# A change to a kernel

A Trainium2 kernel in raw Bass for eight cores. Each change is traced through the code before it is run; then its result is given, and at the end why.

## The inputs

From the reference program:

~~~python
kernel_name = 'mk_seq_postln_d2_jaxref_r8_812db2'
~~~

The reference program's inputs, by name, type and shape, before any split over the cores:

~~~text
L0_attn_x: float32 [4, 512, 512]
L0_attn_wq: float32 [512, 4096]
L0_attn_wk: float32 [512, 1024]
L0_attn_wv: float32 [512, 1024]
L0_attn_wo: float32 [4096, 512]
L0_ffn_w12: float32 [1024, 512]
L0_ffn_b12: float32 [1024]
L0_ffn_w3: float32 [512, 512]
L0_ffn_b3: float32 [512]
L1_attn_w_attn: float32 [512, 1536]
L1_attn_b_attn: float32 [1536]
L1_attn_w_proj: float32 [512, 512]
L1_attn_b_proj: float32 [512]
L1_ffn_w12: float32 [1024, 512]
L1_ffn_b12: float32 [1024]
L1_ffn_w3: float32 [512, 512]
L1_ffn_b3: float32 [512]
~~~

## The kernel

This version passes the check below. Parts that the changes do not touch are left out, as marked.

~~~python
import numpy as np
import concourse.bass as bass
from concourse import mybir
from contextlib import ExitStack
P = 128
CORES = 8
BATCH, SEQ, HID = 4, 512, 512
SHARE = CORES // BATCH
TT = SEQ // P
HC = HID // P
GROUPS, QH, HD = 8, 4, 128
L0_SCALE = float(HD) ** -0.5
# ... lines 13 to 24 left out
LOADS = [("kv0", "kv0", 1024), ("q0", "q0", 2048), ("kv1", "kv1", 1024), ("q1", "q1", 2048), ("o0", "o0", 2048)]
for _g in range(2, GROUPS):
    LOADS += [(f"kv{_g}", f"kv{_g % 2}", 1024), (f"q{_g}", f"q{_g % 2}", 2048),
              (f"o{_g - 1}", f"o{(_g - 1) % 2}", 2048)]
LOADS += [("up0a", "q0", 2048), ("o7", "o1", 2048), ("up0b", "q1", 2048), ("down0", "o0", 2048),
          ("key1", "kv", 2048), ("value1", "o1", 2048), ("query1", "q0", 2048), ("up1a", "q1", 2048),
          ("proj1", "o0", 2048), ("up1b", "o1", 2048), ("down1", "kv", 2048)]
SLOPES = ((2.0 ** (-2.0 ** (-(np.log2(H1) - 3)))) ** np.arange(1, H1 + 1, dtype=np.float32)).astype(np.float32)
LOAD_NO = {name: m for m, (name, _, _) in enumerate(LOADS)}
EARLY = 2
FIRST_FILL, LN_FILL = 20, 24
Q0_STAGE = ((0, 512), (1, 512), (0, 0), (1, 0))
SLOT = {name: slot for name, slot, _ in LOADS}
def build(nc, x, xT, weights, b12, b12_rows, battn, bias_rows, rope, mask0, rel, ident, headscale, out):
    f32, f32r, i32 = mybir.dt.float32, mybir.dt.float32r, mybir.dt.int32
    ALU, ACT = mybir.AluOpType, mybir.ActivationFunctionType
    ctx = ExitStack()
    with ctx:
        def sb(name, shape, dt=f32):
            return ctx.enter_context(nc.sbuf_tensor(name, shape, dt))
        def sem(name):
            return ctx.enter_context(nc.semaphore(name))
        stage = sb("stage", [P, 2, 1024])
        w_h = {s: sb(f"w{s}_h", [P, HC * 512], f32r) for s in ("q0", "q1", "o0", "o1", "kv")}
        w_l = {s: sb(f"w{s}_l", [P, HC * 512], f32r) for s in ("q0", "q1", "o0", "o1", "kv")}
        xn = sb("xn", [P, TT, HID])
        xT_h = sb("xT_h", [P, HC, SEQ], f32r)
        xT_l = sb("xT_l", [P, HC, SEQ], f32r)
        k_hl = sb("k_hl", [P, 2, 2, SEQ], f32r)
        q_hl = sb("q_hl", [P, 2, 2, SEQ], f32r)
        v_hl = sb("v_hl", [P, 2, 2, TT, P], f32r)
        with nc.sbuf_tensor("pT_hl", [P, 2, 2, 7 * P], f32r) as pT_hl:
            pass
        v_pad = sb("v_pad", [P, TT, HID // PR * 3 * D1])
        v_pad_rest = sb("v_pad_rest", [P, 2 * 2 * 7 * P - TT * HID // PR * 3 * D1])
        ring = sb("ring", [P, 4, 512])
        aT_h = sb("aT_h", [P, 4, SEQ], f32r)
        aT_l = sb("aT_l", [P, 4, SEQ], f32r)
        probs_all = sb("probs", [P, 2048])
        work = sb("work", [P, 5, 512])
        tables = sb("tables", [P, 3 * SEQ])
        rel_t = sb("rel_t", [P, ROW])
        ident_t = sb("ident_t", [P, P])
        headscale_t = sb("headscale_t", [P, CH, 2])
        bias_t = sb("bias_t", [P, HID])
        b12_t = sb("b12_t", [P, 8])
        hb12_t = sb("hb12_t", [P, 8])
        battn_t = sb("battn_t", [P, 8])
        negmax = sb("negmax", [P, 8])
        negmax1 = sb("negmax1", [P, 12])
        sums = sb("sums", [P, 8])
        recips = sb("recips", [P, 8])
# ... lines 77 to 82 stand in the diff
        q_h, q_l = q_hl[:, 0], q_hl[:, 1]
        pT_h, pT_l = pT_hl[:, 0], pT_hl[:, 1]
        x_raw = probs_all[:, :].rearrange("p (c s) -> p c s", c=HC)
        probs = probs_all[:, 0:1024].rearrange("p (a i k) -> p a i k", a=2, k=P)
        pT_raw = ring[:, :, :].rearrange("p a k -> p (a k)").rearrange("p (a j d k) -> p a j d k", a=2, d=2, k=P)
        cos_t, sin_t = tables[:, 0:SEQ], tables[:, SEQ:2 * SEQ]
        masks_t = tables[:, 2 * SEQ:2 * SEQ + 3 * P]
        older_t, same_T, older_T = (masks_t[:, a:a + P] for a in (0, P, 2 * P))
        bv_row, q_raw = tables[:, 0:HID], tuple(tables[:, a:a + OWN] for a in (HID, HID + OWN))
        recip_rows = tables[:, HID + 2 * OWN:HID + 3 * OWN].rearrange("p (i h d) -> p i h d", i=2, d=D1)
        work_all = work[:, :, :].rearrange("p a k -> p (a k)")
        probs_ring = [probs_all[:, 512 * a:512 * a + 512] for a in range(4)] + [ring[:, a, :] for a in (0, 1)]
        pT_ring = [work[:, a, :] for a in range(4)] + [ring[:, a, :] for a in (2, 3)]
        recipT, out1T = work[:, 4, 0:OWN], work[:, 4, OWN:2 * OWN]
        brows = stage[:, 0, :].rearrange("p (s f) -> p s f", s=2)
        gates = probs_all[:, :].rearrange("p (i s f) -> p i s f", i=2, s=2)
        tanhs = work_all[:, 0:2 * HID].rearrange("p (i s f) -> p i s f", i=2, s=2)
        k1_h, k1_l = (b[:, :, :, :].rearrange("p l b k -> p (l b) k") for b in (k_hl, q_hl))
        q1_h = v_hl[:, :, :, :, :].rearrange("p l b (e t) d -> p (l b) e (t d)", e=2)
        q1_l = (aT_h, aT_l)
        bank = [ctx.enter_context(nc.psum_tensor(f"bank{i}", [P, 512], f32)) for i in range(8)]
        A, S, T, O = bank[0:2], bank[2:4], bank[4:6], bank[6:8]
        S_pair = [b[:, :].rearrange("p (i d k) -> p i d k", i=2, d=2) for b in S]
        SC = bank[2], bank[3], bank[0], bank[1]
        s_ident = sem("identity_loaded")
        s_zeros = sem("zeros_ready")
        s_rope = sem("rotary_loaded")
        s_mask = sem("mask_loaded")
        s_const = sem("constants_loaded")
        s_rel = sem("distances_loaded")
        s_hb = sem("halved_bias_ready")
        s_x = sem("x_loaded")
        s_xraw = [sem(f"x_transposed_loaded{c}") for c in range(HC)]
        s_x0_h = sem("x_transposed_high_done")
        s_x0 = sem("x_transposed_ready")
        s_stage = [sem(f"stage_full{i}") for i in range(2)]
        s_high = sem("weights_high_done")
        s_high0 = sem("first_weights_high_done")
        s_q0raw = [sem(f"first_query_weights_loaded{h}") for h in range(QH)]
        s_q0 = sem("first_head_query_weights_split")
        s_split = [sem(f"weights_split{i}") for i in range(2)]
        s_bias = sem("bias_row_loaded")
        s_bv = sem("value_bias_row_loaded")
        s_biased = sem("residual_biased")
        s_store = sem("out_stored")
        s_ln = sem("layernorm_done")
        s_tr = sem("xT_bank_full")
        s_tr_h = sem("xT_high_done")
        s_xT = sem("xT_ready")
        s_a = [sem(f"proj_bank_full{i}") for i in range(2)]
# ... lines 133 to 165 left out
        s_down = sem("ffn_down_bank_full")
        s_added = sem("ffn_down_added")
        s1_own = sem("own_tokens_gathered")
        s1_vproj = sem("l1_value_bank_full")
        s1_v = sem("l1_values_ready")
        s1_kproj = sem("l1_key_bank_full")
        s1_kh = sem("l1_k_high_done")
        s1_k = sem("l1_k_ready")
        s1_qproj = sem("l1_query_bank_full")
        s1_qraw = sem("l1_q_copied")
        s1_qh = sem("l1_q_high_done")
        s1_q = sem("l1_q_ready")
        s1_s = sem("l1_scores_full")
        s1_zero = sem("l1_value_gaps_zeroed")
        s1_masked = sem("l1_scores_masked")
        s1_exp = sem("l1_exp_done")
        s1_t = sem("l1_transposes_full")
        s1_pT = [sem(f"l1_pT_copied{i}") for i in range(2)]
        s1_pv = sem("l1_quad_pv_done")
        s1_recip = sem("l1_reciprocals_ready")
        s1_rows = sem("l1_reciprocal_rows_ready")
        s1_rowsT = sem("l1_reciprocal_bank_full")
        s1_recipT = sem("l1_reciprocals_transposed")
        s1_out = sem("l1_out_normalised")
        s1_aT_h = sem("l1_aT_high_done")
        s1_aT = sem("l1_aT_ready")
        s1_pr = sem("l1_proj_full")
        s_rows = sem("up_bias_rows_loaded")
        s2_tr = sem("own_xT_bank_full")
        s2_tr_h = sem("own_xT_high_done")
        s2_xT = sem("own_xT_ready")
        s2_up = sem("own_up_bank_full")
        s2_add = sem("own_up_biased")
        s2_tanh = sem("own_tanh_done")
        s2_g = sem("own_gated")
        s2_gtr = sem("own_gated_bank_full")
        s2_g_h = sem("own_gated_high_done")
        s2_gT = sem("own_gated_ready")
        s2_down = sem("own_down_bank_full")
        c_dve = sem("vector_chain")
        s_seen = {e: sem(f"wait_passed_{e}") for e in ("dve", "pool")}
        N_ROPE, N_CONST = 2, 3
        LAST = GROUPS - 1
        HALF_TILES = ((0, 1), (2, 3))
        OWN_TILES = (0, 2)
        LN_TILES = (*HALF_TILES, *HALF_TILES, (0,), (2,), OWN_TILES)
        LN_DONE = (0, 2, 4, 6, 8, 9, 10)
        TRANSPOSES = ((0, (0, 1), 0), (1, (2, 3), 256), (2, (0, 1), 0), (3, (2, 3), 256))
        FFNS = ((1, 0, (0, 1)), (2, 256, (2, 3)))
        V_BANK = (0, 1, 6, 7)
# ... lines 216 to 221 stand in the diff
        def word(ap):
            return ap.bitcast(f32)
        def slot_of(name):
            slot = SLOT[name]
            return ("kv", 1024 if slot == "kv1" else 0) if slot.startswith("kv") else (slot, 0)
        def split_parts(name, i):
            key, off = slot_of(name)
            half = LOADS[LOAD_NO[name]][2] // 2
            return key, slice(off + i * half, off + (i + 1) * half), stage[:, i, 0:half]
        def stage_no(name, i):
            return LOAD_NO[name] - (LOAD_NO[name] > LOAD_NO["q0"])
        def q0_parts(h):
            i, at = Q0_STAGE[h]
            return slice(h * HC * P, (h + 1) * HC * P), stage[:, i, at:at + HC * P]
        def bank_uses(b, n):
            if n == 0:
                return 0
            return 3 * n - 1 if b else max(2, 3 * n - 2)
        def q_at(n, h):
            if n == 0:
                return ((1, 0), (0, 0), (1, 1), (0, 1))[h]
            return ((1, 0), (1, 1), (0, 2 - (n == 1)), (1, 2))[h]
        def q_done(n, h):
            b, use = q_at(n, h)
            return bank_uses(b, n) + use + 1
        def v_done(n):
            return bank_uses(0, n) + 1 + (n > 1)
        T_USE = (0, 2, 3, 4)
        def t_at(n, h):
            u = 5 * n + (1 if h is None else T_USE[h])
            return u % 2, u // 2
        def slope(H):
            return float(SLOPES[H])
        UNITS = 3 * H1 // 2
        QUADS, DUOS = UNITS // 4, UNITS // 2
        RING = 6
        def heads_of(u):
            quad, r = divmod(u, 4)
            c, kind = divmod(quad, 3)
            H = c * HPC + 2 * r
            if kind == 0:
                return [(H + e, 0, slice(e * XK, (e + 1) * XK)) for e in range(2)]
            return [(H + kind - 1, 1, slice(0, YK))]
        def outs_of(c):
            return (slice(0, OWN),) if c < CH - 1 else (slice(0, P), slice(P, OWN))
        def quad_of(c, i):
            return 3 * c + (2 if c < CH - 1 or i == 1 else 0)
        def out_no(c, i):
            return c + i
        block = ctx.enter_context(nc.Block())
        @block.sync
        def _(sp):
            def load_half(name, i):
                m = LOAD_NO[name]
                cols = LOADS[m][2] // 2
                after(sp, s_split[i], m)
                sp.dma_start(stage[:, i, 0:cols], weights[name][:, i * cols:(i + 1) * cols]).then_inc(s_stage[i], 16)
# ... lines 279 to 286 left out
            def load_q0(h):
                _, raw = q0_parts(h)
                sp.dma_start(raw, weights["q0"][:, h * HC * P:(h + 1) * HC * P]).then_inc(s_q0raw[h], 16)
            load_half("kv0", 0)
            for c in range(HC):
# ... lines 292 to 306 left out
            sp.dma_start(xn[:, :, :], x).then_inc(s_x, 16)
# ... lines 308 to 311 left out
            for name, _, _ in LOADS[4:LOAD_NO["value1"] + 1]:
# ... lines 313 to 321 left out
            load("down1")
            sp.wait_ge(s_split[0], len(LOADS))
            sp.dma_start(stage[:, 0, :], b12_rows).then_inc(s_rows, 16)
            for i, t in enumerate(OWN_TILES):
                sp.wait_ge(s_ln, LN_DONE[-1] + i + 1)
                sp.dma_start(out[:, i, :], xn[:, t, :]).then_inc(s_store, 16)
            sp.wait_ge(s_store, 2 * 16)
        @block.gpsimd
        def _(pool):
            highs = [0]
            def split_part(key, part, src):
                pool.sem_inc(s_seen["pool"], 1)
                for a in range(part.start, part.stop, 256):
                    piece, raw = slice(a, a + 256), src[:, a - part.start:a - part.start + 256]
                    highs[0] += 1
                    nc.gpsimd.tensor_copy(w_h[key][:, piece], raw).then_inc(s_high, 1)
                    pool.wait_ge(s_high, highs[0])
                    last = nc.gpsimd.tensor_tensor(w_l[key][:, piece], raw, word(w_h[key][:, piece]), ALU.subtract)
# ... lines 340 to 346 left out
            def add_bias(k, transposed, tiles):
                pool.wait_ge(s_bias, 16 * k + 16)
                pool.wait_ge(s_tr, transposed)
                for t in tiles:
                    nc.gpsimd.tensor_tensor(xn[:, t, :], xn[:, t, :], bias_t[:, :], ALU.add).then_inc(s_biased, 1)
            def add_own_bias(i):
# ... lines 353 to 355 left out
                nc.gpsimd.tensor_tensor(xn[:, t, :], xn[:, t, :], bias_t[:, :], ALU.add).then_inc(s_biased, 1)
# ... lines 357 to 361 left out
            for name, _, _ in LOADS[EARLY:LOAD_NO["query1"]]:
# ... lines 363 to 397 left out
            split("down1")
            for c in range(CH - 1):
# ... lines 400 to 404 left out
                nc.gpsimd.tensor_copy(aT_h[:, c, 0:OWN], out1T).then_inc(s1_aT_h, 1)
                pool.wait_ge(s1_aT_h, c + 1)
                nc.gpsimd.tensor_tensor(aT_l[:, c, 0:OWN], out1T, word(aT_h[:, c, 0:OWN]), ALU.subtract).then_inc(s1_aT, 1)
            pool.wait_ge(s_bias, 48)
            for i, t in enumerate(OWN_TILES):
                pool.wait_ge(s2_tr, 2 * i + 2)
                nc.gpsimd.tensor_tensor(xn[:, t, :], xn[:, t, :], bias_t[:, :], ALU.add).then_inc(s_biased, 1)
        def three(out_ap, ah, al, bh, bl, first=True, last=True, skip=False):
            nc.tensor.matmul(out_ap, ah, bh, start=first, stop=False, skip_group_check=skip)
            nc.tensor.matmul(out_ap, ah, bl, start=False, stop=False, skip_group_check=skip)
            return nc.tensor.matmul(out_ap, al, bh, start=False, stop=last, skip_group_check=skip)
        def project(out_ap, name, width, col, moving, each=None, chunks=range(HC)):
            key, off = slot_of(name)
            for c in chunks:
# ... lines 419 to 421 left out
                last = three(out_ap, w_h[key][:, a:a + P], w_l[key][:, a:a + P],
                             moving(xT_h, c), moving(xT_l, c), c == 0, c == HC - 1)
# ... lines 424 to 428 left out
        def down(out_ap, name, lo, chunks=range(4)):
            key, _ = slot_of(name)
            for c in chunks:
                last = three(out_ap, aT_h[:, c, lo:lo + P], aT_l[:, c, lo:lo + P],
                             w_h[key][:, c * 512:(c + 1) * 512], w_l[key][:, c * 512:(c + 1) * 512],
                             c == 0, c == 3)
            return last
        def k_bank(n):
            return O[1] if n < 2 else A[0]
        def v_bank(n):
            return O[0] if n == 0 else A[0]
        @block.tensor
        def _(pe):
# ... lines 442 to 446 left out
            def transpose_x(ev):
                ln, tiles, _ = TRANSPOSES[ev]
                after(pe, s_xT, 2 * ev)
                if ev == 0:
                    pe.wait_ge(s_pT_raw, QH * GROUPS)
                    for _ in range(LN_FILL):
                        nc.tensor.transpose(T[0][:, 0:P], ident_t[:, :], ident_t[:, :])
                for i, t in enumerate(tiles):
                    pe.wait_ge(s_ln, LN_DONE[ln] + i + 1)
                    for c in range(HC):
                        at = (c % 2) * 256 + i * P
                        last = nc.tensor.transpose(T[c // 2][:, at:at + P], xn[:, t, c * P:(c + 1) * P], ident_t[:, :])
# ... lines 459 to 465 left out
            def project_early(out_ap, name, width, moving, ev):
                w, _ = slot_of(name)
                for c in range(HC):
                    if c % 2 == 0:
                        pe.wait_ge(s_tr_h, 2 * ev + c // 2 + 1)
                    a = slice(c * width, c * width + P)
                    nc.tensor.matmul(out_ap, w_h[w][:, a], moving(xT_h, c), start=c == 0, stop=False)
                    nc.tensor.matmul(out_ap, w_l[w][:, a], moving(xT_h, c), start=False, stop=False)
                for c in range(HC):
                    xT_chunk(ev)(c)
                    nc.tensor.matmul(out_ap, w_h[w][:, c * width:c * width + P], moving(xT_l, c), start=False,
                                     stop=c == HC - 1)
            def l0_step(n):
# ... lines 479 to 490 left out
                def v(n):
# ... lines 492 to 494 left out
                    project(v_bank(n)[:, :], f"kv{n}", P, HC * P, all_tokens).then_inc(s_a[0] if n else s_kv0, 1)
                def q(n, h):
# ... lines 497 to 502 left out
                    project(A[b][:, :], f"q{n}", P, h * HC * P, all_tokens).then_inc(s_a[b], 1)
                def scores(h):
# ... lines 505 to 507 left out
                    for i in range(TT):
# ... lines 509 to 512 left out
                        last = three(S[i // 2][:, (i % 2) * 256 + lo:(i % 2) * 256 + 256],
# ... lines 514 to 541 left out
                def pv(n, h):
# ... lines 543 to 549 left out
                    for j in range(TT):
                        w = 2 * P if j < 3 else P
                        seg = slice(j * 2 * P, j * 2 * P + w)
                        last = three(O[b][:, j * P:j * P + w], v_hl[:, p, 0, j, :], v_hl[:, p, 1, j, :],
                                     pT_h[:, h % 2, seg], pT_l[:, h % 2, seg], j == 0, j == 3, skip=True)
                    last.then_inc(s_o[b], 1)
                def wo_tile(t):
# ... lines 557 to 561 left out
                    if t == 0:
                        down(O[b][:, :], f"o{n1}", 0, range(3))
                        pe.wait_ge(s_aT, 4 * n1 + 4)
                        down(O[b][:, :], f"o{n1}", 0, (3,)).then_inc(s_o[b], 1)
                    else:
                        down(O[b][:, :], f"o{n1}", t * P).then_inc(s_o[b], 1)
                def wo_last(t, chunks):
                    for c in chunks:
                        if t == 0:
                            pe.wait_ge(s_aT, 4 * n1 + c + 1)
                        last = down(bank[t][:, :], f"o{n1}", t * P, (c,))
                    if chunks[-1] == HC - 1:
# ... lines 574 to 641 left out
            def ffn_up(f, ms):
                needed, lo, _ = FFNS[f]
                def tokens(part, c):
                    return part[:, c, lo:lo + 256]
                for m in ms:
# ... lines 647 to 650 left out
                    if m == 0:
                        project_early(bank[m][:, 0:256], name, 512, tokens, needed - 1)
                    else:
                        project(bank[m][:, 0:256], name, 512, (m % 2) * P, tokens)
                    project(bank[m][:, 256:512], name, 512, 256 + (m % 2) * P, tokens).then_inc(s_up, 1)
            def ffn_down(f, chunks):
                _, lo, _ = FFNS[f]
# ... lines 658 to 660 left out
                for c in chunks:
                    pe.wait_ge(s_gT, 4 * f + c + 1)
                    for i in range(2):
                        last = down(O[i][:, :], "down0", lo + i * P, (c,))
                        if c == 3:
                            last.then_inc(s_down, 1)
            def l1_values(t):
                if t == 0:
                    weights_ready("value1")
                for c in range(HC):
                    if t == 0:
                        xT_chunk(2)(c)
                    last = three(bank[V_BANK[t]][:, :], xT_h[:, c, t * P:(t + 1) * P], xT_l[:, c, t * P:(t + 1) * P],
                                 w_h["o1"][:, c * 512:(c + 1) * 512], w_l["o1"][:, c * 512:(c + 1) * 512],
                                 c == 0, c == HC - 1)
                last.then_inc(s1_vproj, 1)
            def l1_keys(c, half):
                if half == 0:
# ... lines 679 to 682 left out
                tokens = slice(half * 256, half * 256 + 256)
                last = project(K_BANK[c][:, tokens], "key1", 512, c * P, lambda part, k: part[:, k, tokens],
                               xT_chunk(3) if half else None)
                if half:
# ... lines 687 to 694 left out
            def l1_scores(n):
# ... lines 696 to 699 left out
                for i in range(len(heads_of(4 * n))):
                    for term in range(3):
                        for u in range(4 * n, 4 * n + 4):
                            H, which, cols = heads_of(u)[i]
                            rows, own = slice(u % 4 * PR, (u % 4 + 1) * PR), slice(which * P, (which + 1) * P)
                            low_q = q1_l[H % 2][rows, c, OWN + own.start:OWN + own.stop]
                            last = nc.tensor.matmul(
                                SC[u % 4][:, cols], low_q if term == 2 else q1_h[rows, c, H % 2, own],
# ... lines 708 to 719 left out
            def l1_pv(n):
# ... lines 721 to 733 left out
                out_ap = O[c % 2]
                blocks = [(e, j) for e in range(2) for j in range(2)] if kind == 0 else [(kind - 1, j) for j in range(4)]
                own = slice(0, P) if kind == 0 else slice(P, OWN)
# ... lines 737 to 745 left out
            def l1_recip_transposes(c, i):
                pe.wait_ge(s1_rows, out_no(c, i) + 1)
                for t in range(2) if c < CH - 1 else (i,):
                    last = nc.tensor.transpose(O[c % 2][:, OWN + t * P:OWN + (t + 1) * P],
# ... lines 750 to 759 left out
                        pe.wait_ge(s1_aT, CH + i)
                    last = down(PROJ_BANK[i][:, :], "proj1", i * P, (c,))
                if chunks[-1] == CH - 1:
                    last.then_inc(s1_pr, 1)
            def own_transposes(i):
                pe.wait_ge(s_ln, LN_DONE[4 + i] + 1)
                if i == 1:
                    for b in range(2):
                        pe.wait_ge(s1_pT[b], UNITS // 2)
                else:
                    pe.wait_ge(s1_masked, UNITS)
                for c in range(HC):
                    last = nc.tensor.transpose(XT_BANK[i][c // 2][:, c % 2 * P:(c % 2 + 1) * P],
                                               xn[:, OWN_TILES[i], c * P:(c + 1) * P], ident_t[:, :])
                    if c % 2:
                        last.then_inc(s2_tr, 1)
            def own_up(i, half, parts=(0, 1)):
                name = f"up1{'ab'[half]}"
                key, _ = slot_of(name)
                if i == 0 and parts[0] == 0:
                    weights_ready(name)
                    pe.wait_ge(s1_masked, UNITS)
                after(pe, s2_add, (half + 1) * i)
                out_ap, tokens = UP_BANK[half][:, :], slice(i * P, (i + 1) * P)
                for c, part in [(c, part) for part in parts for c in range(HC)]:
                    weights = slice(c * 512, (c + 1) * 512)
                    if c % 2 == 0:
                        pe.wait_ge((s2_tr_h, s2_xT)[part], 2 * i + c // 2 + 1)
                    if part == 0:
                        nc.tensor.matmul(out_ap, xT_h[:, c, tokens], w_h[key][:, weights], start=c == 0, stop=False)
                        nc.tensor.matmul(out_ap, xT_h[:, c, tokens], w_l[key][:, weights], start=False, stop=False)
                    else:
                        last = nc.tensor.matmul(out_ap, xT_l[:, c, tokens], w_h[key][:, weights], start=False,
                                                stop=c == HC - 1)
                if 1 in parts:
                    last.then_inc(s2_up, 1)
            def own_gated_transposes(i, half):
                pe.wait_ge(s2_g, 2 * i + half + 1)
                pe.wait_ge(s2_xT, 2 * i + 2)
                for k in range(2):
                    last = nc.tensor.transpose(GT_BANK[i][half][:, k * P:(k + 1) * P], gates[:, i, half, k * P:(k + 1) * P],
                                               ident_t[:, :])
                last.then_inc(s2_gtr, 1)
            def own_down(i, chunks):
                if i == chunks[0] == 0:
                    weights_ready("down1")
                pe.wait_ge(s1_out, CH + 1)
                for c in chunks:
                    if c % 2 == 0:
                        pe.wait_ge(s2_gT, 2 * i + c // 2 + 1)
# ... lines 810 to 815 stand in the diff
            for n in range(GROUPS + 1):
                l0_step(n)
            transpose_x(0)
            ffn_up(0, range(3))
            transpose_x(1)
            ffn_up(0, (3,))
            ffn_up(1, (0, 1))
            ffn_down(0, range(4))
            ffn_up(1, (2, 3))
            ffn_down(1, range(2))
            transpose_x(2)
            ffn_down(1, range(2, 4))
            l1_values(0)
            l1_values(1)
            l1_keys(0, 0)
            l1_keys(1, 0)
            transpose_x(3)
            l1_keys(2, 0)
            l1_keys(3, 0)
            l1_keys(0, 1)
            l1_keys(1, 1)
            l1_queries(0)
            l1_keys(2, 1)
            l1_keys(3, 1)
            l1_scores(0)
            l1_queries(1)
            l1_values(2)
            l1_values(3)
            for n in range(QUADS):
                if n + 1 < QUADS:
                    l1_scores(n + 1)
                l1_transposes(4 * n)
                l1_transposes(4 * n + 1)
                if n > 0:
                    l1_pv(n - 1)
                    if n % 3 == 0:
                        l1_recip_transposes(n // 3 - 1, 0)
                    if n == QUADS - 2:
                        l1_recip_transposes(CH - 1, 0)
                if n < 2:
                    l1_queries(n + 2)
                l1_transposes(4 * n + 2)
                l1_transposes(4 * n + 3)
            l1_proj(0, range(CH))
            l1_pv(QUADS - 1)
            l1_recip_transposes(CH - 1, 1)
            l1_proj(1, range(CH - 1))
            own_transposes(0)
            l1_proj(1, (CH - 1,))
            own_up(0, 0)
            own_up(0, 1, (0,))
            own_transposes(1)
            own_up(0, 1, (1,))
            own_up(1, 0)
            own_gated_transposes(0, 0)
            own_gated_transposes(0, 1)
            own_up(1, 1)
            own_down(0, range(2))
# ... lines 874 to 880 stand in the diff
                return nc.scalar.activation(dst, src, ACT.Copy)
            def transpose_x(ev):
                lo = TRANSPOSES[ev][2]
                for b in range(2):
                    act.wait_ge(s_tr, 2 * ev + b + 1)
                    copy(xT_h[:, 2 * b:2 * b + 2, lo:lo + 256], T[b][:, :].rearrange("p (c s) -> p c s", c=2)) \
                        .then_inc(s_tr_h, 1)
            def l0_step(n):
                front, back = n < GROUPS, n > 0
                n1, p = n - 1, n % 2
                def swap(n, item):
                    b, full = (0, bank_uses(0, n) + 1) if item == 0 else (q_at(n, item - 1)[0], q_done(n, item - 1))
                    sbuf = item % 2
                    sidx = (3 * n + item // 2) if sbuf == 0 else (2 * n + item // 2)
                    src = k_bank(n) if item == 0 else A[b]
                    if item == 0 and n < 2:
                        act.wait_ge(s_kv0, 1 + 2 * n)
                    else:
                        act.wait_ge(s_a[b], full)
                    after(act, s_swap_free[sbuf], sidx)
                    copy(work[0:64, sbuf, :], src[64:128, :])
                    copy(work[64:128, sbuf, :], src[0:64, :]).then_inc(s_swap[sbuf], 1)
                def high(n, item):
                    dst = k_h[:, n % 2, :] if item == 0 else q_h[:, (item - 1) % 2, :]
                    act.wait_ge(s_rot, 5 * n + item + 1)
                    copy(dst, work[:, 2 + item % 2, :]).then_inc(s_rot_h, 1)
                def v_copy():
                    if n == 0:
                        act.wait_ge(s_kv0, 2)
                    else:
                        act.wait_ge(s_a[0], v_done(n))
                    copy(work[:, 4, :], v_bank(n)[:, :]).then_inc(s_vT, 1)
                    if n > 0:
                        act.wait_ge(s_vT, n + 1)
                        act.sem_inc(s_a_free[0], 1)
                def exps(h):
                    for i in range(TT):
                        act.wait_ge(s_masked, 8 * n + 2 * h + i // 2 + 1)
                        col = (h % 2) * 4 + i
                        nc.scalar.activation(probs[:, h % 2, i, :], S_pair[i // 2][:, i % 2, 1, :], ACT.Exp,
                                             bias=negmax[:, col:col + 1], scale=1.0,
                                             accum_out=sums[:, col:col + 1]).then_inc(s_exp, 1)
                def scale_probs(n, h):
                    act.wait_ge(s_recip, 4 * n + h + 1)
                    c0 = (h % 2) * 4
                    for i in range(TT):
                        pr = probs[:, h % 2, i, :]
                        last = nc.scalar.activation(pr, pr, ACT.Copy, scale=recips[:, c0 + i:c0 + i + 1])
                    last.then_inc(s_p, 1)
                def pT_high(n, h):
# ... lines 931 to 937 left out
                def aT_high(n, h):
                    act.wait_ge(s_o[h % 2], 4 * n + h // 2 + 1)
                    copy(aT_h[:, h, :], O[h % 2][:, :]).then_inc(s_aT_h, 1)
# ... lines 941 to 1007 left out
            def ffn_tanh(f, m):
                act.wait_ge(s_up, 4 * f + m + 1)
                after(act, s_g, 4 * f + m - 1)
                nc.scalar.activation(work[:, m % 2, 0:256], bank[m][:, 0:256], ACT.Tanh, scale=0.5,
                                     bias=hb12_t[:, m:m + 1]).then_inc(s_tanh, 1)
            def gated_high(f, m):
                lo = FFNS[f][1]
                act.wait_ge(s_g, 4 * f + m + 1)
                copy(aT_h[:, m, lo:lo + 256], work[:, 2 + m % 2, 0:256]).then_inc(s_g_h, 1)
            def gather_own(i):
                act.wait_ge(s_tr, 2 * (2 + i) + 2)
                t = OWN_TILES[i]
                copy(xn[64:P, t, :], xn[0:64, t + 1, :]).then_inc(s1_own, 1)
# ... lines 1021 to 1033 left out
            def l1_exp(u):
                act.wait_ge(s1_masked, u + 1)
                for H, which, cols in heads_of(u):
                    nm = (u % RING) * 2 + H % 2
                    pr = probs_ring[u % RING][:, cols]
# ... lines 1039 to 1050 left out
            def l1_recipT(c, i):
                cols = outs_of(c)[i]
                act.wait_ge(s1_rowsT, out_no(c, i) + 1)
                after(act, s1_out, out_no(c, i))
                copy(recipT[:, cols], O[c % 2][:, OWN + cols.start:OWN + cols.stop]).then_inc(s1_recipT, 1)
            def l1_aT_high(c, i):
                cols = outs_of(c)[i]
                act.wait_ge(s1_out, out_no(c, i) + 1)
                copy(aT_h[:, c, cols], out1T[:, cols]).then_inc(s1_aT_h, 1)
# ... lines 1060 to 1064 left out
            def own_tanh(i, half):
                act.wait_ge(s2_add, 2 * i + half + 1)
                nc.scalar.activation(tanhs[:, i, half, :], gates[:, i, half, 0:256], ACT.Tanh,
                                     scale=0.5).then_inc(s2_tanh, 1)
            def own_gated_high(i, half):
                act.wait_ge(s2_gtr, 2 * i + half + 1)
                copy(aT_h[:, 2 * half:2 * half + 2, i * P:(i + 1) * P],
                     GT_BANK[i][half][:, 0:256].rearrange("p (c s) -> p c s", c=2)).then_inc(s2_g_h, 1)
            def first_weights_high(name, i):
                key, part, src = split_parts(name, i)
                act.wait_ge(s_stage[i], 16 * LOAD_NO[name] + 16)
                copy(w_h[key][:, part], src).then_inc(s_high0, 1)
            def first_queries_high(h):
                part, raw = q0_parts(h)
                act.wait_ge(s_q0raw[h], 16)
                copy(w_h["q0"][:, part], raw).then_inc(s_high0, 1)
# ... lines 1081 to 1084 left out
            for c in range(HC):
# ... lines 1086 to 1153 left out
        def _(dve):
            count = [0]
            def link(ins):
                count[0] += 1
                ins.then_inc(c_dve, 1)
                dve.wait_ge(c_dve, count[0])
            nc.vector.memset(work[:, 2, 0:P], 0.0).then_inc(s_zeros, 1)
            link(nc.vector.memset(S[0][:, 0:P], -BIG))
# ... lines 1162 to 1169 left out
            def l0_step(n):
                front, back = n < GROUPS, n > 0
                n1, p = n - 1, n % 2
                def rotate(n, item):
# ... lines 1174 to 1185 left out
                    link(nc.vector.tensor_tensor(work[:, sbuf, :], work[:, sbuf, :], sin_t, ALU.mult))
                    nc.vector.tensor_tensor(rot, rot, work[:, sbuf, :], ALU.add).then_inc(s_rot, 1)
# ... lines 1188 to 1233 left out
                def aT_low(n, h):
                    dve.wait_ge(s_aT_h, 4 * n + h + 1)
                    low(aT_l[:, h, :], O[h % 2][:, :], aT_h[:, h, :]).then_inc(s_aT, 1)
                    dve.wait_ge(s_aT, 4 * n + h + 1)
                    dve.sem_inc(s_o_free[h % 2], 1)
                def accumulate(t):
                    if n1 == 0 and t == 0:
                        dve.wait_ge(s_x, 16)
                    if n1 == LAST:
                        dve.wait_ge(s_wo_last, t + 1)
                        nc.vector.tensor_tensor(xn[:, t, :], bank[t][:, :], xn[:, t, :], ALU.add).then_inc(s_whole, 1)
                        return
                    dve.wait_ge(s_o[t % 2], 4 * n1 + 3 + t // 2)
                    nc.vector.tensor_tensor(xn[:, t, :], O[t % 2][:, :], xn[:, t, :], ALU.add) \
# ... lines 1248 to 1334 left out
            def ln_tile_stats(k, t):
                link(nc.vector.bn_stats(stats[:, k, :], xn[:, t, :]))
                link(nc.vector.bn_aggr(meanvar[:, k, :], stats[:, k, :]))
            def ln_stats(ln):
                for i, t in enumerate(LN_TILES[ln]):
                    ln_tile_stats(ln_slot(ln, i), t)
            def ln_slot(ln, i):
                return OWN_TILES.index(LN_TILES[ln][i]) if len(LN_TILES[ln]) == 1 else i
            def ln_rsqrt(ln, steps):
                first = ln_slot(ln, 0)
                cols = slice(first, first + len(LN_TILES[ln]))
                half, y = newton[:, 0, cols], newton[:, 1, cols]
                for step in steps:
                    if step == 0:
                        link(nc.vector.tensor_scalar(half, meanvar[:, cols, 1], EPS, -0.5, ALU.add, ALU.mult))
                        link(nc.vector.tensor_scalar(y.bitcast(i32), half.bitcast(i32), 1, None, ALU.logical_shift_right))
                        link(nc.vector.tensor_scalar(y.bitcast(i32), y.bitcast(i32), -1.0, RSQRT_MAGIC, ALU.mult, ALU.add))
                        continue
                    for k in range(first, cols.stop):
                        half_k, y_k, z_k = (newton[:, j, k:k + 1] for j in range(3))
                        dve.wait_ge(c_dve, count[0] - (cols.stop - first) + 1)
                        nc.vector.tensor_scalar(z_k, y_k, y_k, half_k, ALU.mult, ALU.mult).then_inc(c_dve, 1)
                        count[0] += 1
                    for k in range(first, cols.stop):
                        half_k, y_k, z_k = (newton[:, j, k:k + 1] for j in range(3))
                        dve.wait_ge(c_dve, count[0] - (cols.stop - first) + 1)
                        nc.vector.tensor_scalar(y_k, z_k, 1.5, y_k, ALU.add, ALU.mult).then_inc(c_dve, 1)
                        count[0] += 1
                dve.wait_ge(c_dve, count[0])
            def ln_apply(ln):
                for i, t in enumerate(LN_TILES[ln]):
                    k = ln_slot(ln, i)
                    nc.vector.tensor_scalar(xn[:, t, :], xn[:, t, :], meanvar[:, k, 0:1], newton[:, 1, k:k + 1],
# ... lines 1368 to 1372 left out
            def ffn_gate(f, m):
                e, g = work[:, m % 2, 0:256], work[:, 2 + m % 2, 0:256]
                dve.wait_ge(s_tanh, 4 * f + m + 1)
                link(nc.vector.tensor_scalar(e, e, 0.5, 0.5, ALU.mult, ALU.add))
                link(nc.vector.scalar_tensor_tensor(g, bank[m][:, 0:256], b12_t[:, m:m + 1], e, ALU.add, ALU.mult))
                nc.vector.scalar_tensor_tensor(g, bank[m][:, 256:512], b12_t[:, 4 + m:5 + m], g,
                                               ALU.add, ALU.mult).then_inc(s_g, 1)
            def gated_low(f, m):
                lo = FFNS[f][1]
                dve.wait_ge(s_g_h, 4 * f + m + 1)
                low(aT_l[:, m, lo:lo + 256], work[:, 2 + m % 2, 0:256], aT_h[:, m, lo:lo + 256]).then_inc(s_gT, 1)
            def ffn_residual(f):
                _, _, tiles = FFNS[f]
                dve.wait_ge(s_biased, 2 * f + 2)
                for i, t in enumerate(tiles):
                    dve.wait_ge(s_down, 2 * f + i + 1)
                    last = nc.vector.tensor_tensor(xn[:, t, :], O[i][:, :], xn[:, t, :], ALU.add)
                last.then_inc(s_added, 1)
                dve.wait_ge(s_added, f + 1)
            def l1_values(t):
# ... lines 1393 to 1398 left out
                nc.vector.tensor_tensor(pairs, halves(bank[V_BANK[t]][:, :]), halves(bv_row), ALU.add).then_inc(s1_v, 1)
            def l1_k_low(c):
                dve.wait_ge(s1_kh, c + 1)
                nc.vector.scalar_tensor_tensor(k1_l[:, c, :], K_BANK[c][:, :], battn_t[:, CH + c:CH + c + 1],
                                               word(k1_h[:, c, :]), ALU.add, ALU.subtract).then_inc(s1_k, 1)
# ... lines 1404 to 1408 left out
            def l1_mask(u):
# ... lines 1410 to 1413 left out
                for H, which, cols in heads_of(u):
                    nm = (u % RING) * 2 + H % 2
                    last = nc.vector.tensor_tensor_reduce(
                        out=probs_ring[u % RING][:, cols], in0=SC[u % 4][:, cols],
                        in1=rel_t[:, XK:ROW] if which else rel_t[:, 0:XK],
                        scale=-slope(H), scalar=BIG, op0=ALU.add, op1=ALU.min, accum_out=negmax1[:, nm:nm + 1])
                last.then_inc(s1_masked, 1)
            def l1_pT(u):
                dve.wait_ge(s1_t, u + 1)
                after(dve, s1_pv, (u - RING) // 4 + 1)
                nc.vector.tensor_copy(pT_ring[u % RING], T[u % 2][:, :]).then_inc(s1_pT[u % 2], 1)
            def l1_recip(c, i):
                which = slice(0, 2) if c < CH - 1 else slice(i, i + 1)
                heads = slice(c * HPC, (c + 1) * HPC)
                dve.wait_ge(s1_exp, 4 * quad_of(c, i) + 4)
                nc.vector.reciprocal(recips1[:, which, heads], sums1[:, which, heads]).then_inc(s1_recip, 1)
            def l1_normalise(c, i):
                cols = outs_of(c)[i]
                dve.wait_ge(s1_recipT, out_no(c, i) + 1)
                after(dve, s1_aT, out_no(c, i))
                dve.wait_ge(s1_pv, quad_of(c, i) + 1)
                nc.vector.tensor_tensor(out1T[:, cols], O[c % 2][:, cols], recipT[:, cols], ALU.mult).then_inc(s1_out, 1)
            def l1_aT_low(c, i):
                cols = outs_of(c)[i]
                dve.wait_ge(s1_aT_h, out_no(c, i) + 1)
                low(aT_l[:, c, cols], out1T[:, cols], aT_h[:, c, cols]).then_inc(s1_aT, 1)
            def l1_residual(i):
                t = OWN_TILES[i]
                dve.wait_ge(s_biased, 4 + i + 1)
                dve.wait_ge(s1_pr, i + 1)
                link(nc.vector.tensor_tensor(xn[:, t, :], PROJ_BANK[i][:, :], xn[:, t, :], ALU.add))
            def own_xT_low(i):
                for b in range(2):
                    dve.wait_ge(s2_tr_h, 2 * i + b + 1)
                    cols = slice(i * P, (i + 1) * P)
                    low(xT_l[:, 2 * b:2 * b + 2, cols],
                        XT_BANK[i][b][:, 0:256].rearrange("p (c s) -> p c s", c=2),
                        xT_h[:, 2 * b:2 * b + 2, cols]).then_inc(s2_xT, 1)
            def own_add(i, half):
                if i == half == 0:
                    dve.wait_ge(s_rows, 16)
                dve.wait_ge(s2_up, 2 * i + half + 1)
                nc.vector.tensor_tensor(gates[:, i, half, :], UP_BANK[half][:, :], brows[:, half, :], ALU.add) \
                    .then_inc(s2_add, 1)
            def own_gate(i, half):
                th, x1, x2 = tanhs[:, i, half, :], gates[:, i, half, 0:256], gates[:, i, half, 256:512]
                dve.wait_ge(s2_tanh, 2 * i + half + 1)
                link(nc.vector.scalar_tensor_tensor(th, th, 1.0, x1, ALU.add, ALU.mult))
                nc.vector.scalar_tensor_tensor(x1, th, 0.5, x2, ALU.mult, ALU.mult).then_inc(s2_g, 1)
            def own_gated_low(i, half):
                dve.wait_ge(s2_g_h, 2 * i + half + 1)
                dst = (slice(None), slice(2 * half, 2 * half + 2), slice(i * P, (i + 1) * P))
                low(aT_l[dst], GT_BANK[i][half][:, 0:256].rearrange("p (c s) -> p c s", c=2), aT_h[dst]).then_inc(s2_gT, 1)
# ... lines 1467 to 1475 stand in the diff
                low(w_l[key][:, part], src, w_h[key][:, part]).then_inc(s_split[i], 1)
            def first_queries_low(h):
                part, raw = q0_parts(h)
                dve.wait_ge(s_high0, h + 2)
                low(w_l["q0"][:, part], raw, w_h["q0"][:, part]).then_inc(s_split[0] if h else s_q0, 1)
            def x_low(c):
                dve.wait_ge(s_x0_h, c + 1)
                low(xT_l[:, c, :], x_raw[:, c, :], xT_h[:, c, :]).then_inc(s_x0, 1)
            first_weights_low("kv0", 0)
            for c in range(HC):
                x_low(c)
            first_queries_low(0)
            dve.wait_ge(s_rope, 16 * N_ROPE)
            for n in range(GROUPS + 1):
                l0_step(n)
                if n == 2:
                    dve.wait_ge(s_const, 16 * N_CONST)
                    nc.vector.tensor_scalar(hb12_t[:, :], b12_t[:, :], 0.5, None, ALU.mult).then_inc(s_hb, 1)
            transpose_x(0)
            dve.wait_ge(s_whole, TT)
            layernorm(1)
            ffn_gate(0, 0)
            ffn_gate(0, 1)
            gated_low(0, 0)
            transpose_x(1)
            for f in range(2):
                for m in range(4):
                    if (f, m) == (1, 2):
                        gated_low(1, 1)
                        ffn_residual(0)
                        layernorm(2)
                    if f > 0 or m >= 2:
                        ffn_gate(f, m)
                    if (f, m) > (0, 1) and (f, m) != (1, 2):
                        gated_low(*divmod(4 * f + m - 1, 4))
            gated_low(1, 3)
            transpose_x(2)
            ffn_residual(1)
            layernorm(3)
            l1_values(0)
            l1_values(1)
            transpose_x(3)
            l1_k_low(0)
            l1_k_low(1)
            l1_q_low(0)
            l1_k_low(2)
            l1_k_low(3)
            dve.wait_ge(s_rel, 16)
            for u in range(4):
                l1_mask(u)
# ... lines 1526 to 1567 left out
            for half in range(2):
                own_gate(0, half)
# ... lines 1570 to 1586 left out
def position_tables(share):
    local, order = token_order(share)
    half = HD // 2
    inv = (np.float32(10000.0) ** (-np.arange(half, dtype=np.float32) / np.float32(half))).astype(np.float32)
# ... lines 1591 to 1600 left out
def kernel(**inputs):
# ... lines 1602 to 1637 left out
    for core in range(CORES):
# ... lines 1639 to 1641 left out
        maps.append({**shared, **position_tables(share),
                     "x": np.ascontiguousarray(xb.reshape(TT, P, HID).transpose(1, 0, 2)),
                     "xT": np.ascontiguousarray(xb.T.reshape(HC, P, SEQ).transpose(1, 0, 2))})
# ... lines 1645 to 1651 left out
    for core in range(CORES):
# ... lines 1653 to 1656 left out
~~~

## The check

Each version is built for the chip and then run in the instruction-level simulator with its race detector on. The run must end, and the outputs must be finite and agree with the reference within bounds. A version can fail by a data race, a semaphore race, a deadlock, NaN or inf, wrong values, a read of memory that it has not written, or a refusal by the build. The simulator fills memory that was never written with NaN and refuses most reads of bytes that still belong to an earlier tile.

## Change 1, to the kernel above

~~~diff
--- before.py
+++ after.py
@@ -77,6 +77,7 @@
         sums1 = sb("sums1", [P, 2, H1])
         recips1 = sb("recips1", [P, 2, H1])
         stats = sb("stats", [P, 2, 6])
+        half_stats = sb("half_stats", [P, 2, 6])
         meanvar = sb("meanvar", [P, 2, 2])
         newton = sb("newton", [P, 3, 2])
         k_h, k_l = k_hl[:, 0], k_hl[:, 1]
@@ -216,6 +217,7 @@
         K_BANK, Q_BANK1 = (bank[2], bank[3], bank[0], bank[1]), (T[0], T[1], O[0], O[1])
         PROJ_BANK = (O[0], bank[0])
         XT_BANK, UP_BANK, GT_BANK, DOWN_BANK = ((bank[3], O[0]), T), bank[1:3], ((bank[3], bank[0]), T), O
+        HALF_BANK = (O[1], bank[0])
         def after(eng, s, count):
             if count > 0:
                 eng.wait_ge(s, count)
@@ -810,6 +812,17 @@
                     last = down(DOWN_BANK[i][:, :], "down1", i * P, (c,))
                 if chunks[-1] == HC - 1:
                     last.then_inc(s2_down, 1)
+            def own_down_halves(i):
+                key, _ = slot_of("down1")
+                for c in (0, 2):
+                    pe.wait_ge(s2_gT, 2 * i + c // 2 + 1)
+                    for half in range(2):
+                        for k in (c, c + 1):
+                            w = slice(k * 512 + half * 256, k * 512 + half * 256 + 256)
+                            last = three(HALF_BANK[half][:, 0:256], aT_h[:, k, i * P:(i + 1) * P],
+                                         aT_l[:, k, i * P:(i + 1) * P], w_h[key][:, w], w_l[key][:, w], k == 0, k == 3)
+                        if c == 2:
+                            last.then_inc(s2_down, 1)
             pe.wait_ge(s_zeros, 1)
             for _ in range(FIRST_FILL):
                 nc.tensor.matmul(T[0][:, 0:P], work[:, 2, 0:P], work[:, 2, 0:P], start=True, stop=True)
@@ -874,7 +887,7 @@
             own_gated_transposes(1, 0)
             own_down(0, range(2, HC))
             own_gated_transposes(1, 1)
-            own_down(1, range(HC))
+            own_down_halves(1)
         @block.scalar
         def _(act):
             def copy(dst, src):
@@ -1467,9 +1480,17 @@
             def own_residual(i):
                 t = OWN_TILES[i]
                 dve.wait_ge(s_biased, 6 + i + 1)
-                dve.wait_ge(s2_down, i + 1)
-                link(nc.vector.tensor_tensor(xn[:, t, :], DOWN_BANK[i][:, :], xn[:, t, :], ALU.add))
-                ln_tile_stats(i, t)
+                if i == 0:
+                    dve.wait_ge(s2_down, 1)
+                    link(nc.vector.tensor_tensor(xn[:, t, :], DOWN_BANK[i][:, :], xn[:, t, :], ALU.add))
+                    ln_tile_stats(i, t)
+                    return
+                for half in range(2):
+                    cols = slice(half * 256, half * 256 + 256)
+                    dve.wait_ge(s2_down, 2 + half)
+                    link(nc.vector.tensor_tensor(xn[:, t, cols], HALF_BANK[half][:, 0:256], xn[:, t, cols], ALU.add))
+                    link(nc.vector.bn_stats(half_stats[:, half, :], xn[:, t, cols]))
+                link(nc.vector.bn_aggr(meanvar[:, i, :], half_stats[:, :, :]))
             def first_weights_low(name, i):
                 key, part, src = split_parts(name, i)
                 dve.wait_ge(s_high0, 1)
~~~

### Trace

1. Hunks in order, no judgement.
 - Allocation: `half_stats = sb("half_stats", [P, 2, 6])`, 48 bytes per partition, between `stats` and `meanvar`.
 - Name: `HALF_BANK = (O[1], bank[0])`, that is banks 7 and 0.
 - TensorE: new `own_down_halves(i)`. It reads `aT_h`, `aT_l` and the `down1` weights, writes columns 0:256 of banks 7 and 0, waits on `s2_gT` and increments `s2_down`.
 - TensorE call: `own_down(1, range(HC))` becomes `own_down_halves(1)`.
 - VectorE: `own_residual(1)` becomes two half adds, two `bn_stats` and one `bn_aggr`, with waits of 2 and 3 on `s2_down`.

2. Space. `stage` 8192, ten weight buffers 81920, `xn` 8192, `xT` pair 16384, and `k_hl`, `q_hl`, `v_hl` 24576 make 139264. `v_pad` plus its rest is the 14336 of `pT_hl`: 153600. `ring` 8192, `aT` pair 16384, `probs` 8192, `work` 10240, `tables` 6144: 202752. `rel_t` is `ROW` wide; the two-element slices `e * XK` in a 512 bank suggest XK 256 and YK 512, so 3072: 205824. `ident_t` 512, `headscale_t` 32, `bias_t` 2048, and the small vectors about 840 give close to 209256. With 48 more it is 209304. The Trainium skill, "SBUF — State Buffer", gives about 208 KiB usable, 212992 bytes. About 3.6 KiB stays free, even with small alignment padding. XK and H1 are inferred because their definitions are left out. The `pT_hl` alias is laid down before the new tensor, so it does not shift.

3. TensorE loop by hand, i = 1. `slot_of("down1")` gives ("kv", 0).
 - c = 0: wait `s2_gT` >= 3. Half 0, bank 7: k = 0 with weights 0:256 and `first` true, k = 1 with 512:768. Half 1, bank 0: k = 0 with 256:512 and `first` true, k = 1 with 768:1024. No increment.
 - c = 2: wait `s2_gT` >= 4. Half 0: k = 2 with 1024:1280, k = 3 with 1536:1792, `last` true, increment. Half 1: k = 2 with 1280:1536, k = 3 with 1792:2048, increment.
 `down` uses `c * 512:(c + 1) * 512` per chunk, so each half is exactly output columns half*256 onward. The last slice ends at 2048, inside the buffer. The same twelve products per output element are summed in the same k order.

4. Do the interleaved groups clear each other? Both are open between c = 0 and c = 2, each having begun with a start. The zero region of a start is one 2 KiB bank times the quadrants written, and the groups lie in banks 7 and 0. Neither start touches the other's bits. Each bank gets one start at k = 0 and one stop at k = 3. Earlier bits, such as those of the transposes in bank 0, are cleared by that start.

5. Are the inputs ready? `own_gated_low(i, half)` writes `aT_l` chunks 2*half and 2*half+1 after `s2_g_h`, then increments `s2_gT`. The counts for i = 1 are 3 and 4. A wait of 3 covers chunks 0 and 1 of tokens 128:256, and 4 covers chunks 2 and 3. ScalarE's `aT_h` writes lie before those increments through `s2_g_h`. The weights' `weights_ready("down1")` is in `own_down(0, range(2))`, earlier on the same queue.

6. The new function drops `pe.wait_ge(s1_out, CH + 1)`. Could bank 7 still be read by the layer-1 normalisation? `own_down(0, range(2))` and `own_down(0, range(2, HC))` both execute that wait earlier in TensorE program order. `out_no(CH - 1, 1) + 1` is CH + 1, so all normalisations have finished; each had waited for `s1_recipT`, so ScalarE's reads of bank 7 are over too. The removed wait was already satisfied.

7. Bank 0 is the new tenant. Who used it last? `GT_BANK[0]` is (bank 3, bank 0), so `own_gated_transposes(0, 1)` writes it, `own_gated_high(0, 1)` on ScalarE reads it, and `own_gated_low(0, 1)` on VectorE reads it. Can a start at c = 0 overwrite it or collide with those reads? The low read increments `s2_gT` to 2, after waiting for `s2_g_h` >= 2, which the ScalarE read raises. TensorE has waited for 2 in `own_down(0, range(2, HC))` and for 3 here. Both readers are therefore finished. The preceding reader, `l1_residual(1)` on `PROJ_BANK[1]`, is a linked VectorE read of data from before those transposes. Its place in the VectorE body is left out, but those same transposes already had to follow it, and nothing here comes earlier. `UP_BANK` is banks 1 and 2, and `GT_BANK[1]` is banks 4 and 5, so nothing printed after that touches bank 0.

8. Can the VectorE read of one half collide with the TensorE write of the other? At `s2_down` = 2, VectorE reads bank 7 while TensorE may still write bank 0. These are separate banks. At 3 the bank 0 group is complete and TensorE has no further work.

9. Semaphore counts. `own_down(0, ...)` adds one at `chunks[-1] == HC - 1`: 1. The halves add one each: 2, then 3. The increments sit on matmuls, and the Trainium skill, "TensorE: Matmul & The Clock Gate", says matmuls complete in program order. Value 2 thus means half 0, not half 1. VectorE waits for 1, 2 and 3. The maximum wait equals the final count, so no starvation arises. No other wait on `s2_down` is printed.

10. VectorE trips. `s_biased` >= 8 precedes both halves, so GpSimd's bias add on xn tile 2 has finished. Half 0 adds into columns 0:256 (`link`), `bn_stats` reads them and fills `half_stats[:, 0, :]` (`link`). Half 1 does the same for 256:512 and slot 1. The aggregate then reads both slots, both written and waited for, and writes `meanvar[:, 1, :]`. Each add has one PSUM operand and one SBUF operand in fp32, writes SBUF, and has equal shapes [128, 256]. Both inputs start at partition 0, so no cross-quadrant case appears.

11. Does a [P, 2, 6] input to `bn_aggr` give the right mean and variance? It is 12 contiguous values, two records of 6 elements. The passing call aggregates one such record. Both halves cover 256 elements, so the weights are equal whichever way they are carried. The Trainium skill does not say how many records this instruction takes; its purpose is combining records, and the operand is a plain contiguous one. This is the main residual uncertainty, of value or build.

12. Does the later Newton step still count properly? Every new VectorE instruction goes through `link`, which raises `count[0]` with the increment. `ln_rsqrt` works relative to `count[0]`. The lines that call it for the last tile are left out, but for that tile they need `meanvar` slot 1, as `ln_tile_stats(1, 2)` filled it. The old `stats` slot 1 has no other printed reader.

13. Forecast: no fault found. The riskiest new access is the first write to bank 0, closed by `pe.wait_ge(s2_gT, 2 * i + c // 2 + 1)` with value 3. The two-record aggregate keeps a small doubt. The version is expected to pass.

Verdict before the run: it passes the check (chance of passing: 91 in 100).

### Result

The version passed the check. It also gave the right result on a Trainium2 chip.

## Why change 1 passed

A near version failed with a data race:

~~~text
PsumBankConflict: PSUM bank conflict (core 0): DVE READ(bank7) and the earlier PE WRITE(bank7) both use PSUM bank 7, partitions 0-31, and nothing orders them: the earlier instruction is PE instruction #3104 and engine DVE is only synchronized with PE instructions through #3092.
Prior Instruction I-4921 :  PE Matmult out=[dt.float32@bank7_set+256:[[512, 128], [1, 256]]] in=[dt.float32r@wkv_h_set+1792:[[2048, 128], [1, 256]], dt.float32r@aT_l_set+1664:[[2048, 128], [1, 128]]] start_tensor_calc=False stop_tensor_calc=True tile_size=(128, 128) tile_position=(0, 0)  update:S[own_down_bank_full]++1
[cut]
~~~

From that version to this one:

~~~diff
--- before.py
+++ after.py
@@ -218,4 +218,5 @@
         PROJ_BANK = (O[0], bank[0])
         XT_BANK, UP_BANK, GT_BANK, DOWN_BANK = ((bank[3], O[0]), T), bank[1:3], ((bank[3], bank[0]), T), O
+        HALF_BANK = (O[1], bank[0])
         def after(eng, s, count):
             if count > 0:
@@ -813,13 +814,14 @@
                     last.then_inc(s2_down, 1)
             def own_down_halves(i):
-                pe.wait_ge(s2_gT, 2 * i + 2)
-                for half in range(2):
-                    cols = slice(half * 256, half * 256 + 256)
-                    for c in range(HC):
-                        key, _ = slot_of("down1")
-                        w = slice(c * 512 + half * 256, c * 512 + half * 256 + 256)
-                        last = three(DOWN_BANK[i][:, cols], aT_h[:, c, i * P:(i + 1) * P], aT_l[:, c, i * P:(i + 1) * P],
-                                     w_h[key][:, w], w_l[key][:, w], c == 0, c == 3)
-                    last.then_inc(s2_down, 1)
+                key, _ = slot_of("down1")
+                for c in (0, 2):
+                    pe.wait_ge(s2_gT, 2 * i + c // 2 + 1)
+                    for half in range(2):
+                        for k in (c, c + 1):
+                            w = slice(k * 512 + half * 256, k * 512 + half * 256 + 256)
+                            last = three(HALF_BANK[half][:, 0:256], aT_h[:, k, i * P:(i + 1) * P],
+                                         aT_l[:, k, i * P:(i + 1) * P], w_h[key][:, w], w_l[key][:, w], k == 0, k == 3)
+                        if c == 2:
+                            last.then_inc(s2_down, 1)
             pe.wait_ge(s_zeros, 1)
             for _ in range(FIRST_FILL):
@@ -1487,5 +1489,5 @@
                     cols = slice(half * 256, half * 256 + 256)
                     dve.wait_ge(s2_down, 2 + half)
-                    link(nc.vector.tensor_tensor(xn[:, t, cols], DOWN_BANK[i][:, cols], xn[:, t, cols], ALU.add))
+                    link(nc.vector.tensor_tensor(xn[:, t, cols], HALF_BANK[half][:, 0:256], xn[:, t, cols], ALU.add))
                     link(nc.vector.bn_stats(half_stats[:, half, :], xn[:, t, cols]))
                 link(nc.vector.bn_aggr(meanvar[:, i, :], half_stats[:, :, :]))
~~~

The change could most easily break where VectorE adds half 0 while TensorE still multiplies half 1. In this version the halves use `HALF_BANK = (O[1], bank[0])`, banks 7 and 0. When `s2_down` reaches 2, bank 7 is complete and only bank 0 is still being written.

In the near version both halves were column ranges of `DOWN_BANK[1]`, which is bank 7. `s2_down` = 2 covered PE instruction #3092. Half 1 then ran four chunks of three matmuls, ending at #3104. Its message shows `bank7_set+256` with weights at `+1792`, the last product of half 1. The columns were disjoint, but the bank and partitions were the same. The PSUM skill page and the message both state the deciding rule: two engines on one bank and quadrant need an order, whatever the columns.

The new tenant of bank 0 is also safe. `pe.wait_ge(s2_gT, 2 * i + c // 2 + 1)` asks for 3 at i = 1. The second increment already follows ScalarE's and VectorE's reads of the `GT_BANK[0][1]` contents. Interleaving these two groups, each with its own start over the same quadrants, also needs separate banks, since each group's start clears the bits of its own whole bank on the quadrants written.

The trace in hindsight. Step 8 decided it, with step 7 closing bank 0. One side remark is false: step 12, "has no other printed reader". `ln_stats` calls `ln_tile_stats(i, t)` on two-tile norms, so `bn_aggr` reads `stats` slot 1 there. It is harmless, because `bn_stats` writes the slot just before. Step 7 left `l1_residual(1)` to the earlier transposes; `own_transposes(1)` waits on the `s_ln` count of tile 2's norm, which likely follows that residual, though the calling lines are left out. Step 2 inferred XK and H1, and step 12 relied on unseen calls. The pass, on the chip too, settles the doubts about space and the two-record `bn_aggr`.

To carry over. When a matmul output is split so that another engine can read one part while TensorE still writes the other, check that the parts lie in different PSUM banks or quadrants, not merely different columns, and that the new bank's last readers are covered by a wait on TensorE.
